# A change to a kernel

A Trainium2 kernel in Tile for eight cores. Each change is traced through the code before it is run; then its result is given, and at the end why.

## The inputs

From the reference program:

~~~python
kernel_name = 'mk_early_fusion_d1_tok_img1024_r4_94bd29'
~~~

The reference program's inputs, by name, type and shape, before any split over the cores:

~~~text
x: bfloat16 [32, 3, 96, 96]
txt: bfloat16 [32, 32, 256]
L0_tok_W: bfloat16 [256, 768]
L0_tok_b: bfloat16 [256]
L0_tok_pos_embd: bfloat16 [1, 36, 256]
L0_attn_Wqkv: bfloat16 [768, 256]
L0_attn_Wg: bfloat16 [16, 256]
L0_attn_bg: bfloat16 [16]
L0_attn_Wb: bfloat16 [16, 256]
L0_attn_bb: bfloat16 [16]
L0_attn_Wout: bfloat16 [256, 256]
L0_ffn_router_w: bfloat16 [256, 8]
L0_ffn_w1: bfloat16 [8, 256, 256]
L0_ffn_w2: bfloat16 [8, 256, 256]
L0_ffn_shared_gate_up: bfloat16 [256, 512]
L0_ffn_shared_down: bfloat16 [256, 256]
L0_ffn_shared_gate_w: bfloat16 [256, 1]
~~~

## The kernel

This version passes the check below. Parts that the changes do not touch are left out, as marked.

~~~python
# ... lines 1 to 3 stand in the diff
from concourse import mybir
from concourse.replica_groups import get_cc_xor_peer_info
BF = mybir.dt.bfloat16
F32 = mybir.dt.float32
ACT = mybir.ActivationFunctionType
ALU = mybir.AluOpType
AX = mybir.AxisListType
ENG = mybir.EngineType
L = 18
# ... lines 13 to 15 left out
def input_shard_spec():
    batch = ("core_a", "core_b", "hbm")
    return {"x": (batch, None, None, None), "txt": (batch, None, None)}
def _constants():
    p = np.arange(128)
    q, s = p // 32, p % 32
    same = q[:, None] == q[None, :]
    ok = s < L
    t = np.arange(L)
    le = (s[:, None] <= t[None, :]) & ok[:, None]
# ... lines 26 to 42 left out
    pieces["pad"] = np.tile(s >= 16, (128, 1))
    pieces["big"] = np.tile(np.where(np.arange(32) < 16, 30000.0, 0.0), (128, 1))
# ... lines 45 to 48 left out
    bf = np.concatenate([np.asarray(a, np.float32) for a in pieces.values()], axis=1)
    r4 = (p // 16) % 4
    f = np.concatenate([r4[:, None] == np.arange(4)[None, :], r4[:, None] == (np.arange(64) // 16)[None, :]], axis=1)
    return bf.astype(ml_dtypes.bfloat16), cols, f.astype(np.float32)
def kernel(tc, ins, outs):
    nc = tc.nc
    out = outs[0]
    PSUM = bass.MemoryType.PSUM
    V, S, G, T = nc.vector, nc.scalar, nc.gpsimd, nc.tensor
    def dump(name, ap):
        if name in DUMPS:
            nc.sync.dma_start(out=DUMPS[name][tuple(slice(0, n) for n in ap.shape)], in_=ap)
# ... lines 61 to 69 stand in the diff
        xr = wp.tile([72, 1536], BF, name="xr")
        cb = wp.tile([128, cb_np.shape[1]], BF, name="cb")
        cf = wp.tile([128, cf_np.shape[1]], F32, name="cf")
        Wq = wp.tile([128, 6, 256], BF, name="Wq")
        Wgb = wp.tile([32, 256], BF, name="Wgb")
        posb = wp.tile([37, 256], BF, name="posb")
        txt = wp.tile([128, 256], BF, name="txt")
        gbias = wp.tile([1, 32], BF, name="gbias")
        Wo = wp.tile([128, 2, 256], BF, name="Wo")
        w1 = wp.tile([128, 8, 2, 256], BF, name="w1")
        w2 = wp.tile([128, 8, 2, 256], BF, name="w2")
        sgu = wp.tile([128, 2, 512], BF, name="sgu")
        sdn = wp.tile([128, 2, 256], BF, name="sdn")
        rw = wp.tile([128, 2, 9], BF, name="rw")
        xd = ins["x"]
        def load_x(eng, c):
            eng.dma_start(out=xr[24 * c:24 * c + 24, :], in_=xd[:, c].rearrange("b (h y) x -> b h (y x)", h=6))
        nc.scalar.dma_start(out=cb[:, 0:128], in_=cb_d[:, 0:128])
# ... lines 88 to 97 stand in the diff
        nc.gpsimd.dma_start(out=Wgb[16:32, :], in_=ins["L0_attn_Wb"][:, :])
        nc.gpsimd.dma_start(out=gbias[:, 0:16], in_=ins["L0_attn_bg"][None, :])
        nc.gpsimd.dma_start(out=gbias[:, 16:32], in_=ins["L0_attn_bb"][None, :])
        nc.gpsimd.dma_start(out=cf[:], in_=cf_d[:, :])
        nc.sync.dma_start(out=Wo[:], in_=ins["L0_attn_Wout"][:, :].rearrange("(a p) f -> p a f", p=128))
        nc.sync.dma_start(out=rw[:, :, 0:8], in_=ins["L0_ffn_router_w"][:, :].rearrange("(a p) e -> p a e", p=128))
        nc.sync.dma_start(out=rw[:, :, 8:9], in_=ins["L0_ffn_shared_gate_w"][:, :].rearrange("(a p) e -> p a e", p=128))
        nc.sync.dma_start(out=sgu[:], in_=ins["L0_ffn_shared_gate_up"][:, :].rearrange("(a p) f -> p a f", p=128))
        nc.sync.dma_start(out=sdn[:], in_=ins["L0_ffn_shared_down"][:, :].rearrange("(a p) f -> p a f", p=128))
# ... lines 107 to 140 stand in the diff
        Tb = tl([128, L, 2, 32], BF, "Tb")
        TTd = tl([128, 64, 128], BF, "TTd")
        G.memset(Tb[:].rearrange("p a b s -> p (a b s)").bitcast(F32), 0.0)
        G.memset(Tf[:, 0], 0.0)
        G.memset(Tf[:, :, :, 17:18], 0.0)
        KkB = tl([128, 4, 3, 256], BF, "KkB")
        TTc = tl([128, 64, 16], BF, "TTc")
# ... lines 148 to 168 stand in the diff
                    T.transpose(xp[half][:, 72 * w:72 * w + 72], xw[:, w, 128 * half:128 * half + 128], ident[0:72, 0:72])
            for half in range(2):
                for c in range(2):
# ... lines 172 to 387 stand in the diff
                lo, hi = groups[g]
                S.copy(Tb[:, lo:hi, :, 0:L], Tf[:, lo:hi])
                t_ps = pt(BF)
                for t in range(lo, hi):
                    for rows in R2:
                        T.transpose(t_ps[rows, 64 * (t - lo):64 * (t - lo) + 64], Tb[rows, t].rearrange("p b s -> p (b s)"), ident[rows, rows])
                tv = t_ps[:, 0:64 * (hi - lo)].rearrange("p (t u) -> p t u", u=64)
                if g < 3:
                    S.copy(TTc[:, :, lo:hi].rearrange("p u t -> p t u"), tv)
                    return
                for b in range(4):
                    rows = slice(32 * b, 32 * b + 32)
                    V.tensor_copy(TTd[rows, :, 32 * b:32 * b + 16], TTc[rows])
                    S.copy(TTd[rows, :, 32 * b + lo:32 * b + hi].rearrange("p u t -> p t u"), tv[rows])
            for s in range(1, 17):
                n = 17 - s
                for b in range(2):
                    pv = prod[:, b, 0:n, 0:s]
                    V.tensor_tensor(out=pv, in0=Tf[:, s + 1:L, b, s:s + 1].to_broadcast([128, n, s]),
                                    in1=Tf[:, s:s + 1, b, 0:s].to_broadcast([128, n, s]), op=ALU.mult)
                for b in range(2):
                    pv = prod[:, b, 0:n, 0:s]
# ... lines 410 to 423 stand in the diff
        MQ = tl([128, 2, 4, 256], BF, "MQ")
        QeT = tl([128, 3, 2, 128], BF, "QeT")
        OT = tl([128, 2, 272], BF, "OT")
        B4 = [slice(32 * b, 32 * b + 32) for b in range(4)]
        with tc.tile_pool(name="ps4", bufs=1, space=PSUM, reuse_waits="tile") as ps:
            pt = lambda i, dt=F32: ps.tile([128, 512 if dt == F32 else 1024], dt, tag="b%d" % i, name="b%d" % i)
            def apply(bank, k, lhs, rhs, start):
                bv = bank[:, :].rearrange("p (w c f) -> p w c f", w=2, c=4)
# ... lines 432 to 435 left out
            for k in range(4):
                v_ps = pt(k)
# ... lines 438 to 443 stand in the diff
            Rb = lambda c, ht: (yp if c == 1 else xp)[ht][:, 0:256].rearrange("p (b f) -> p b f", b=4)
            Pb = lambda c, ht: (xp if c == 1 else yp)[ht][:, 256:512].rearrange("p (b f) -> p b f", b=4)
            def outer(c, ht, w, stop):
                for q in range(2):
                    for b in range(4):
                        fs = slice(128 * ht + 64 * q, 128 * ht + 64 * q + 64)
                        kk, vw = KkB[:, b, c, fs], VW[:, w, c, fs]
                        o = (Pb if w else Rb)(c, ht)[H2[q], b, :]
                        T.matmul(o, lhsT=vw if w else kk, rhs=kk if w else vw, start=stop or b == 0, stop=stop)
            hmask = cf[:, 4:68].unsqueeze(1).to_broadcast([128, 4, 64])
            def state(c, ht):
                V.tensor_tensor(out=Sb[:, c, :, ht, :], in0=Rb(c, ht), in1=hmask, op=ALU.mult)
            def trans(c, ht):
                a = (c - 1) * 2 + ht
                V.tensor_tensor(out=Pm[:, :, a, :], in0=Pb(c, ht), in1=GI[:, :, a, :], op=ALU.add)
            def chain(c, ht):
                for b in range(4):
                    for rows in H2:
# ... lines 462 to 468 left out
            def flip(ht, qi, oi, eng):
                qe_ps = pt(qi)
                o_ps[ht] = pt(oi)
                fs = slice(128 * ht, 128 * ht + 128)
                for c in range(3):
                    T.matmul(qe_ps[:, 128 * c:128 * c + 128], lhsT=Qg[:, c + 1, fs], rhs=ident, start=c == 0, stop=False)
                for c in range(3):
                    T.matmul(qe_ps[:, 128 * c:128 * c + 128], lhsT=MQ[:, 1, c + 1, fs], rhs=ident, start=False, stop=c == 2)
                eng(QeT[:, :, ht, :], qe_ps[:, 0:384].rearrange("p (c s) -> p c s", c=3))
                for c in range(4):
                    T.matmul(o_ps[ht][:, 128 * c:128 * c + 128], lhsT=MQ[:, 0, c, 128 * ht:128 * ht + 128], rhs=ident, start=c == 0, stop=False)
            def read(ht, c):
                for b in range(4):
                    for rows in H2:
                        T.matmul(o_ps[ht][rows, 128 * c + 32 * b:128 * c + 32 * b + 32], lhsT=Sb[rows, c - 1, b, ht, :],
                                 rhs=QeT[rows, c - 1, ht, 32 * b:32 * b + 32], start=False, stop=(c == 3 and b == 3))
            def collect(ht):
                ov = OT[:, ht, :].rearrange("p (b t) -> p b t", b=4)
# ... lines 487 to 493 stand in the diff
                state(0, ht)
                trans(1, ht)
                outer(2, ht, 1, True)
                outer(1, ht, 0, False)
            mo(0, 0, S.copy)
            for ht in range(2):
                chain(1, ht)
# ... lines 501 to 506 stand in the diff
                chain(2, ht)
                state(2, ht)
            mo(3, 3, S.copy)
            flip(0, 0, 1, V.tensor_copy)
            flip(1, 2, 3, S.copy)
# ... lines 512 to 517 left out
        with tc.tile_pool(name="ps5", bufs=1, space=PSUM, reuse_waits="tile") as ps:
            h2 = tl([128, 3, 256], F32, "h2")
            G.memset(h2[:, 2, :], 0.0)
# ... lines 521 to 524 left out
            hT = tl([128, 2, 384], BF, "hT")
            ut = lambda dt=F32: ps.tile([128, 2, 512 if dt == F32 else 1024], dt, tag="u", name="u", bufs=2)
# ... lines 527 to 535 stand in the diff
                for ht in range(2):
                    T.matmul(pj[j][0:n, :], lhsT=OT[:, ht, 128 * j:128 * j + n], rhs=WoT[:, ht, :], start=ht == 0, stop=ht == 1)
                V.tensor_tensor(out=h2[0:n, j, :], in0=pj[j][0:n, :], in1=hdn[0:n, j, :], op=ALU.add)
            for j in range(3):
                V.bn_stats(out=st2[:, j, :], in_=h2[:, j, :])
            for j in range(3):
                V.bn_aggr(out=mv2[:, j, :], in_=st2[:, j, :])
            dump("h2", h2[:])
# ... lines 544 to 550 stand in the diff
            for j in (0, 2, 1):
                for ft in range(2):
                    T.transpose(x_ps[:, ft, 128 * j:128 * j + 128], xn2[:, j, 128 * ft:128 * ft + 128], ident)
            for ft in range(2):
                (S.copy if ft else V.tensor_copy)(hT[:, ft, :], x_ps[:, ft, 0:384])
# ... lines 556 to 561 left out
            def up(lt_of):
                u = ut()
                for fo in range(2):
                    for ft in range(2):
                        T.matmul(u[:, fo, 0:N], lhsT=lt_of(ft, fo), rhs=hT[:, ft, 0:N], start=ft == 0, stop=ft == 1)
                return u
            def first(e):
                u = up((lambda ft, fo: sgu[:, ft, 128 * fo:128 * fo + 128]) if e == 8 else (lambda ft, fo: w1[:, e, ft, 128 * fo:128 * fo + 128]))
                S.activation(hsb[:, e], u[:, :, 0:N], ACT.Silu)
            def second(e):
                c_ps = ct()
                for j in range(3):
                    T.matmul(c_ps[:, 128 * j:128 * j + NT[j]], lhsT=cw[:, j, e:e + 1].to_broadcast([128, 128]), rhs=ident[:, 0:NT[j]], start=True, stop=True)
                V.tensor_tensor(out=hsb[:, e], in0=hsb[:, e], in1=c_ps[:, 0:N].unsqueeze(1).to_broadcast([128, 2, N]), op=ALU.mult)
            def third(e, j):
                for fo in range(2):
                    wd = sdn[:, fo, :] if e == 8 else w2[:, e, fo, :]
                    f0, f1 = e == order[0] and fo == 0, e == order[-1] and fo == 1
                    if j < 2:
                        T.matmul(y_ps[j], lhsT=hsb[:, e, fo, 128 * j:128 * j + 128], rhs=wd, start=f0, stop=f1 and j == 1)
# ... lines 582 to 588 stand in the diff
                    T.matmul(l_ps[:, 16 * j:16 * j + 9], lhsT=hT[:, ft, 128 * j:128 * j + 128], rhs=rw[:, ft, :], start=ft == 0, stop=ft == 1)
            m8 = tl([128, 3, 8], F32, "m8")
            dl = tl([128, 3, 9], F32, "dl")
            den = tl([128, 3, 8], F32, "den")
            sel = tl([128, 3, 8], F32, "sel")
# ... lines 594 to 598 left out
            V.tensor_tensor(out=dl[:, :, 0:8], in0=m8[:, :, 0:1].to_broadcast([128, 3, 8]), in1=lg[:, :, 0:8], op=ALU.subtract)
            V.tensor_copy(dl[:, :, 8:9], lg[:, :, 8:9])
            first(8)
            S.activation(dl[:], dl[:], ACT.Tanh, scale=0.5)
            u = up(lambda ft, fo: sgu[:, ft, 256 + 128 * fo:384 + 128 * fo])
            V.tensor_tensor(out=sel[:], in0=lg[:, :, 0:8], in1=m8[:, :, 1:2].to_broadcast([128, 3, 8]), op=ALU.is_ge)
            V.tensor_scalar(out=den[:], in0=dl[:, :, 0:8], scalar1=1.0, scalar2=None, op0=ALU.add)
# ... lines 606 to 663 left out
~~~

## The check

Each version is built for the chip and then run in the instruction-level simulator with its race detector on. The run must end, and the outputs must be finite and agree with the reference within bounds. A version can fail by a data race, a semaphore race, a deadlock, NaN or inf, wrong values, a read of memory that it has not written, or a refusal by the build. The simulator fills memory that was never written with NaN and refuses most reads of bytes that still belong to an earlier tile. Tile gives a tile its slot at its first write; tiles of one tag take their slots in the order in which the code first writes them, while other ready work may be reordered; a deadlock over slots is found when the kernel is built. The race detector takes semaphore waits and drains, with what follows from them, as order. Queue order serves between TensorE's matmuls and transposes, except in the row-tile case below; on another engine it does not order a compute instruction's write after an earlier compute instruction's read, whatever the distance. It also counts as data races, when nothing orders them, two engines on one PSUM bank and 32-partition quadrant, reads included; two matmuls from different row tiles of one tiling mode into one bank and quadrant; and two Pool instructions in which different Q7 cores both read or both write the same 16 partitions, the cores being counted from each operand's start partition. A wait on an engine's compute instruction covers its earlier compute instructions. Most reads of SBUF or PSUM bytes last written under another tensor's name are refused, padding included.

## Change 1, to the kernel above

~~~diff
--- before.py
+++ after.py
@@ -1,3 +1,4 @@
+import contextlib
 import numpy as np
 import ml_dtypes
 import concourse.bass as bass
@@ -61,9 +62,9 @@
     cb_np, cc, cf_np = _constants()
     cb_d = nc.inline_tensor(cb_np, name="const_bf")
     cf_d = nc.inline_tensor(cf_np, name="const_f")
-    with tc.tile_pool(name="w", bufs=1) as wp, tc.tile_pool(name="a", bufs=1) as ap_, \
+    with contextlib.ExitStack() as es, tc.tile_pool(name="w", bufs=1) as wp, tc.tile_pool(name="a", bufs=1) as ap_, \
             tc.tile_pool(name="dr", bufs=1, space=bass.MemoryType.DRAM) as drp, \
-            tc.manual_schedule(engines={ENG.PE, ENG.Activation}):
+            tc.manual_schedule(engines={ENG.PE, ENG.Activation, ENG.DVE, ENG.Pool}):
         tl = lambda shape, dt, name: ap_.tile(shape, dt, name=name)
         S.preload_act_table_set("natural_log_exp_and_others")
         Wsb = wp.tile([128, 2, 768], BF, name="Wsb")
@@ -88,10 +89,10 @@
         nc.sync.dma_start(out=Wsb[:], in_=ins["L0_tok_W"][:, :].rearrange("(a p) f -> p a f", p=128))
         load_x(nc.scalar, 0)
         load_x(nc.sync, 1)
-        load_x(nc.scalar, 2)
+        load_x(nc.gpsimd, 2)
         nc.sync.dma_start(out=cb[:, 128:], in_=cb_d[:, 128:])
-        nc.scalar.dma_start(out=txt[:], in_=ins["txt"][:, :, :].rearrange("b t f -> (b t) f"))
-        nc.sync.dma_start(out=Wq[:], in_=ins["L0_attn_Wqkv"][:, :].rearrange("(a p) f -> p a f", p=128))
+        nc.scalar.dma_start(out=Wq[:], in_=ins["L0_attn_Wqkv"][:, :].rearrange("(a p) f -> p a f", p=128))
+        nc.sync.dma_start(out=txt[:], in_=ins["txt"][:, :, :].rearrange("b t f -> (b t) f"))
         nc.gpsimd.dma_start(out=posb[0:36, :], in_=ins["L0_tok_pos_embd"][0])
         nc.gpsimd.dma_start(out=posb[36:37, :], in_=ins["L0_tok_b"][None, :])
         nc.gpsimd.dma_start(out=Wgb[0:16, :], in_=ins["L0_attn_Wg"][:, :])
@@ -107,34 +108,42 @@
         for g in range(2):
             nc.sync.dma_start(out=w1[:, 4 * g:4 * g + 4], in_=ins["L0_ffn_w1"][4 * g:4 * g + 4].rearrange("e (a p) f -> p e a f", p=128))
             nc.sync.dma_start(out=w2[:, 4 * g:4 * g + 4], in_=ins["L0_ffn_w2"][4 * g:4 * g + 4].rearrange("e (a p) f -> p e a f", p=128))
+        zero = wp.tile([128, 2], BF, name="zero")
+        V.memset(zero[:], 0.0)
+        def heat(bank, n):
+            for i in range(n):
+                T.matmul(bank[:, 0:512], lhsT=zero[:, 0:1].to_broadcast([128, 128]), rhs=zero[:, 0:1].to_broadcast([128, 512]), start=True, stop=True)
         C = lambda n: cb[:, cc[n][0]:cc[n][1]]
         ident = C("ident")
         ones = wp.tile([1, 128], BF, name="ones")
         V.memset(ones[:], 1.0)
-        bias_t = wp.tile([128, 2], F32, name="bias_t")
+        bias_t = wp.tile([128, 3], F32, name="bias_t")
         V.memset(bias_t[:, 0:1], 1e-5)
-        V.memset(bias_t[:, 1:2], float(10 * np.log(2.0)))
-        eps_b, ln2_b = bias_t[:, 0:1], bias_t[:, 1:2]
+        V.memset(bias_t[:, 1:2], float(20 * np.log(2.0)))
+        V.memset(bias_t[:, 2:3], float(2.0 ** -60))
+        eps_b, ln2_b, tiny_b = bias_t[:, 0:1], bias_t[:, 1:2], bias_t[:, 2:3]
+        LOW = float(40 * np.log(2.0) - 24 * np.log(10.0))
         xT = tl([128, 2, 2, 3, 128], BF, "xT")
         V.memset(xT[:], 0.0)
         h = wp.tile([128, 4, 256], F32, name="h")
         hd = drp.tile([272, 256], F32, name="hd")
         hdn = wp.tile([128, 3, 256], F32, name="hdn")
-        KQ = tl([128, 4, 2, 256], BF, "KQ")
-        Vv = tl([128, 4, 256], BF, "Vv")
-        KT = tl([128, 2, 16 * L + 32], BF, "KT")
-        G.memset(KT[:].rearrange("p a s -> p (a s)").bitcast(F32), 0.0)
+        raw = tl([128, 2, 2, 16 * L], BF, "raw")
+        RQ = tl([128, 2, 16 * L], BF, "RQ")
         KQm = tl([128, 2, 8, 16, L], BF, "KQm")
-        rn = tl([128, 2, 4, 16], F32, "rn")
+        rn = tl([128, 4, 16], F32, "rn")
         la = tl([128, 64], BF, "la")
         beta = tl([128, 4, 16], F32, "beta")
-        nbt = tl([128, 4, 16], F32, "nbt")
+        brn = tl([128, 4, 16], F32, "brn")
+        nbr = tl([128, 4, 16], F32, "nbr")
+        nrn = tl([128, 4, 16], F32, "nrn")
         nb = tl([128, 64], BF, "nb")
         WoT = wp.tile([128, 2, 256], BF, name="WoT")
         un = lambda t_: t_.rearrange("p (h c r) -> p c h r", c=4, r=4)
         na = lambda t_: t_.rearrange("p c (h r) -> p c h r", r=4)
-        sq = tl([128, 4, 4, 4, 32], BF, "sq")
+        sq = tl([128, 2, 4, 4, 32], BF, "sq")
         G.memset(sq[:].rearrange("p a c b s -> p (a c b s)").bitcast(F32), 0.0)
+        sqq = tl([128, 2, 16 * L], BF, "sqq")
         MT = tl([128, 64, L], BF, "MT")
         MTd = tl([128, 64, 128], BF, "MTd")
         Tf = tl([128, L, 2, L], F32, "Tf")
@@ -148,21 +157,25 @@
         G.memset(KkB[:].rearrange("p b c f -> p (b c f)").bitcast(F32), 0.0)
         G.memset(TTd[:].rearrange("p u t -> p (u t)").bitcast(F32), 0.0)
         G.memset(MTd[:].rearrange("p u t -> p (u t)").bitcast(F32), 0.0)
-        with tc.tile_pool(name="ps1", bufs=8, space=PSUM) as ps:
+        psB = es.enter_context(tc.tile_pool(name="psB", bufs=2, space=PSUM, reuse_waits="tile"))
+        pb = lambda dt=F32: psB.tile([128, 512 if dt == F32 else 1024], dt, tag="e", name="e")
+        with tc.tile_pool(name="ps1", bufs=6, space=PSUM) as ps:
             pt = lambda dt=F32: ps.tile([128, 512 if dt == F32 else 1024], dt, tag="b", name="b")
+            hot = pb()
+            heat(hot, 6)
             WT = wp.tile([128, 6, 256], BF, name="WT")
+            xw = tl([72, 6, 256], BF, "xw")
+            xin = xr[:].rearrange("p (y w x) -> p w y x", y=16, w=6)
+            for g in range(3):
+                (V.tensor_copy if g < 2 else S.copy)(xw[:, 2 * g:2 * g + 2].rearrange("p w (y x) -> p w y x", y=16), xin[:, 2 * g:2 * g + 2])
             for half in range(2):
-                w_ps = pt(BF)
+                w_ps = (pt if half else pb)(BF)
                 for kk in range(3):
                     for et in range(2):
                         o = kk * 256 + et * 128
                         k = 3 * half + kk
                         T.transpose(w_ps[:, o:o + 128], Wsb[:, et, 128 * k:128 * k + 128], ident)
                 (S.copy if half else V.tensor_copy)(WT[:, 3 * half:3 * half + 3, :].rearrange("p a f -> p (a f)"), w_ps[:, 0:768])
-            xw = tl([72, 6, 256], BF, "xw")
-            xin = xr[:].rearrange("p (y w x) -> p w y x", y=16, w=6)
-            for g in range(3):
-                (V.tensor_copy if g < 2 else S.copy)(xw[:, 2 * g:2 * g + 2].rearrange("p w (y x) -> p w y x", y=16), xin[:, 2 * g:2 * g + 2])
             xp = [pt(BF), pt(BF)]
             for w in range(6):
                 for half in range(2):
@@ -172,216 +185,245 @@
                     iv = xp[half][:, 0:432].rearrange("p (w a g h) -> p a g h w", w=6, a=12, g=2)[:, :, c]
                     ov = xT[:, half, c].rearrange("p k (b s) -> p (k b) s", b=4)[:, :, 0:18].rearrange("p a (h w) -> p a h w", h=3)
                     (S.copy if half else V.tensor_copy)(ov, iv)
-            hp_ = [pt() for c in range(4)]
-            for c in (2, 3):
-                T.matmul(hp_[c][:, 0:256], lhsT=C("sel%d" % c), rhs=txt[:], start=True, stop=True)
-            for c in (0, 1):
-                T.matmul(hp_[c][:, 0:256], lhsT=C("sel%d" % c)[0:37, :], rhs=posb[:], start=True, stop=False)
-                for k in range(6):
-                    T.matmul(hp_[c][:, 0:256], lhsT=xT[:, k % 2, c, k // 2, :], rhs=WT[:, k, :], start=False, stop=k == 5)
+            h23 = pt()
+            hp_ = [pt()[:, 0:256], pt()[:, 0:256], h23[:, 0:256], h23[:, 256:512]]
+            WqT = wp.tile([128, 2, 800], BF, name="WqT")
+            def turn_w(ft):
+                q_ps = (pt if ft else pb)(BF)
+                fs = slice(128 * ft, 128 * ft + 128)
+                T.transpose(q_ps[:, 0:32], Wgb[:, fs], ident[0:32, 0:32])
+                for a, dst in ((2, 32), (3, 160), (0, 288), (1, 416), (4, 544), (5, 672)):
+                    T.transpose(q_ps[:, dst:dst + 128], Wq[:, a, fs], ident)
+                return lambda: (V.tensor_copy if ft else S.copy)(WqT[:, ft, :], q_ps[:, 0:800])
             st = tl([128, 4, 6], F32, "st")
             mv = tl([128, 4, 2], F32, "mv")
             rstd = tl([128, 4], F32, "rstd")
             nmr = tl([128, 4], F32, "nmr")
             xn = tl([128, 4, 256], BF, "xn")
             xnT = tl([128, 2, 4, 128], BF, "xnT")
-            for cp in ((2, 3), (0, 1)):
-                for c in cp:
-                    V.bn_stats(out=st[:, c, :], in_=hp_[c][:, 0:256])
-                    V.bn_aggr(out=mv[:, c, :], in_=st[:, c, :])
-                cs = slice(cp[0], cp[0] + 2)
+            def stats(c):
+                V.bn_stats(out=st[:, c, :], in_=hp_[c])
+                V.bn_aggr(out=mv[:, c, :], in_=st[:, c, :])
+            def scales(c0):
+                cs = slice(c0, c0 + 2)
                 S.activation(rstd[:, cs], mv[:, cs, 1], ACT.Ln, bias=eps_b)
                 S.activation(rstd[:, cs], rstd[:, cs], ACT.Exp, scale=-0.5)
-                c0, c1 = cp
+            def norm(c0):
+                c1 = c0 + 1
                 V.scalar_tensor_tensor(out=nmr[:, c1:c1 + 1], in0=mv[:, c1, 0:1], scalar=-1.0, in1=rstd[:, c1:c1 + 1], op0=ALU.mult, op1=ALU.mult)
-                V.tensor_scalar(out=xn[:, c0, :], in0=hp_[c0][:, 0:256], scalar1=mv[:, c0, 0:1], scalar2=rstd[:, c0:c0 + 1], op0=ALU.subtract, op1=ALU.mult)
-                S.activation(xn[:, c1, :], hp_[c1][:, 0:256], ACT.Identity, scale=rstd[:, c1:c1 + 1], bias=nmr[:, c1:c1 + 1])
-                if cp[0] == 2:
-                    WqT = wp.tile([128, 2, 800], BF, name="WqT")
-                    for ft in range(2):
-                        q_ps = pt(BF)
-                        fs = slice(128 * ft, 128 * ft + 128)
-                        T.transpose(q_ps[:, 0:32], Wgb[:, fs], ident[0:32, 0:32])
-                        for a, dst in ((2, 32), (3, 160), (0, 288), (1, 416), (4, 544), (5, 672)):
-                            T.transpose(q_ps[:, dst:dst + 128], Wq[:, a, fs], ident)
-                        (V.tensor_copy if ft else S.copy)(WqT[:, ft, :], q_ps[:, 0:800])
+                V.tensor_scalar(out=xn[:, c0, :], in0=hp_[c0], scalar1=mv[:, c0, 0:1], scalar2=rstd[:, c0:c0 + 1], op0=ALU.subtract, op1=ALU.mult)
+                S.activation(xn[:, c1, :], hp_[c1], ACT.Identity, scale=rstd[:, c1:c1 + 1], bias=nmr[:, c1:c1 + 1])
+            def embed(c):
+                T.matmul(hp_[c], lhsT=C("sel%d" % c)[0:37, :], rhs=posb[:], start=True, stop=False)
+                for k in range(6):
+                    T.matmul(hp_[c], lhsT=xT[:, k % 2, c, k // 2, :], rhs=WT[:, k, :], start=False, stop=k == 5)
+            def turn(cp):
+                cs = slice(cp[0], cp[0] + 2)
                 x_ps = [pt(BF), pt(BF)]
                 for c in cp:
                     for ft in range(2):
                         T.transpose(x_ps[ft][:, 128 * (c % 2):128 * (c % 2) + 128], xn[:, c, 128 * ft:128 * ft + 128], ident)
+                def flush():
+                    for ft in range(2):
+                        (V.tensor_copy if ft else S.copy)(xnT[:, ft, cs, :].rearrange("p c s -> p (c s)"), x_ps[ft][:, 0:256])
+                return flush
+            embed(0)
+            turn_w(0)()
+            embed(1)
+            stats(0)
+            stats(1)
+            scales(0)
+            for c in (2, 3):
+                T.matmul(hp_[c], lhsT=C("sel%d" % c), rhs=txt[:], start=True, stop=True)
+            wq1 = turn_w(1)
+            stats(2)
+            norm(0)
+            stats(3)
+            scales(2)
+            wq1()
+            heat(hot, 4)
+            flush = turn((0, 1))
+            norm(2)
+            flush()
+            V.tensor_copy(h[:, 0, :], hp_[0])
+            S.copy(h[:, 2:4, :].rearrange("p c f -> p (c f)"), h23[:, 0:512])
+            ga = pt()
+            T.matmul(ga[:, 0:128], lhsT=ones[:], rhs=gbias[:].unsqueeze(1).to_broadcast([1, 4, 32]), start=True, stop=False)
+            T.matmul(ga[:, 64:128], lhsT=C("pad")[0:1, :], rhs=C("big")[0:1, :].unsqueeze(1).to_broadcast([1, 2, 32]), start=False, stop=False)
+            heat(hot, 6)
+            turn((2, 3))()
+            V.tensor_copy(h[:, 1, :], hp_[1])
+            for c in range(4):
                 for ft in range(2):
-                    (V.tensor_copy if ft else S.copy)(xnT[:, ft, cs, :].rearrange("p c s -> p (c s)"), x_ps[ft][:, 0:256])
-            raw = tl([128, 4, 16 * L], BF, "raw")
-            for i in (0, 2, 1, 3):
-                f_ps = pt()
-                for ft in range(2):
-                    T.matmul(f_ps[:, 0:288], lhsT=WqT[:, ft, 32 + 128 * i:160 + 128 * i],
-                             rhs=xnT[:, ft].rearrange("p c (b s) -> p c b s", b=4)[:, :, :, 0:L], start=ft == 0, stop=ft == 1)
-                rv = raw[:, i, :].rearrange("p (a s) -> p a s", s=L)
-                sv = sq[:, i].rearrange("p c b s -> p (c b) s")[:, :, 0:L]
-                S.copy(raw[:, i, :], f_ps[:, 0:288])
-                V.tensor_tensor(out=sv, in0=rv, in1=rv, op=ALU.mult)
-            ga = pt()
-            for c in range(4):
-                T.matmul(ga[:, 32 * c:32 * c + 32], lhsT=ones[:], rhs=gbias[:], start=True, stop=False)
-                if c >= 2:
-                    T.matmul(ga[:, 32 * c:32 * c + 32], lhsT=C("pad")[0:1, :], rhs=C("big")[0:1, :], start=False, stop=False)
-                for ft in range(2):
-                    T.matmul(ga[:, 32 * c:32 * c + 32], lhsT=xnT[:, ft, c, :], rhs=WqT[:, ft, 0:32], start=False, stop=ft == 1)
-            gv = ga[:, 0:128].rearrange("p (c g) -> p c g", c=4)
-            ab = tl([128, 64], F32, "ab")
-            mn = tl([128, 64], F32, "mn")
-            eb = tl([128, 4, 16], F32, "eb")
-            S.activation(un(ab[:]), na(gv[:, :, 0:16]), ACT.Abs)
-            S.activation(eb[:], gv[:, :, 16:32], ACT.Exp, scale=-1.0)
-            V.tensor_scalar(out=un(mn[:]), in0=na(gv[:, :, 0:16]), scalar1=0.0, scalar2=None, op0=ALU.min)
-            S.activation(ab[:], ab[:], ACT.Exp, scale=-1.0)
-            S.activation(ab[:], ab[:], ACT.Ln, bias=1.0)
-            s4 = pt()
-            for i in range(4):
-                T.matmul(s4[32 * i:32 * i + 32, 0:288], lhsT=C("headsum"), rhs=sq[:, i, :, :, 0:L], start=True, stop=True)
-            rf = tl([128, 288], F32, "rf")
-            rb = tl([128, 288], BF, "rb")
-            V.tensor_scalar(out=rf[:], in0=s4[:, 0:288], scalar1=1e-24, scalar2=float(2 ** 20), op0=ALU.max, op1=ALU.mult)
-            V.tensor_tensor(out=la[:], in0=mn[:], in1=ab[:], op=ALU.subtract)
-            S.activation(rf[:], rf[:], ACT.Ln)
-            S.activation(rb[:], rf[:], ACT.Exp, scale=-0.5, bias=ln2_b)
-            for c in range(4):
-                S.copy(h[:, c, :], hp_[c][:, 0:256])
+                    T.matmul(ga[:, 32 * c:32 * c + 32], lhsT=xnT[:, ft, c, :], rhs=WqT[:, ft, 0:32], start=False, stop=c == 3 and ft == 1)
             for b in range(4):
                 nc.sync.dma_start(out=hd[68 * b:68 * b + 36].rearrange("(c t) f -> t c f", c=2), in_=h[32 * b:32 * b + 18, 0:2, :])
                 nc.sync.dma_start(out=hd[68 * b + 36:68 * b + 68].rearrange("(c t) f -> t c f", c=2), in_=h[32 * b:32 * b + 16, 2:4, :])
             nc.sync.dma_start(out=hdn[:, 0:2, :], in_=hd[0:256].rearrange("(j p) f -> p j f", p=128))
             nc.sync.dma_start(out=hdn[0:16, 2, :], in_=hd[256:272])
+            f_ps = [None] * 4
+            for i in (0, 2, 1, 3):
+                f_ps[i] = pt()
+                for ft in range(2):
+                    T.matmul(f_ps[i][:, 0:288], lhsT=WqT[:, ft, 32 + 128 * i:160 + 128 * i],
+                             rhs=xnT[:, ft].rearrange("p c (b s) -> p c b s", b=4)[:, :, :, 0:L], start=ft == 0, stop=ft == 1)
+            gv = ga[:, 0:128].rearrange("p (c g) -> p c g", c=4)
+            ab = tl([128, 64], F32, "ab")
+            mn = tl([128, 64], F32, "mn")
+            eb = tl([128, 4, 16], F32, "eb")
             D = tl([128, 64, L], BF, "D")
             r1 = tl([128, 64, L], BF, "r1")
-            for g in range(4):
+            def decay(g, eng):
                 us = slice(16 * g, 16 * g + 16)
-                (G if g % 2 else V).tensor_tensor(out=r1[:, us, :], in0=la[:, us].unsqueeze(2).to_broadcast([128, 16, L]),
-                                                  in1=C("le").unsqueeze(1).to_broadcast([128, 16, L]), op=ALU.mult)
-            n_ps = pt()
-            for c in range(4):
-                for i in range(4):
-                    o = 64 * (i // 2) + 16 * c + 8 * (i % 2)
-                    T.matmul(n_ps[:, o:o + 8], lhsT=sq[:, i, c].rearrange("p b s -> p (b s)"), rhs=C("headsum")[:, 0:8], start=True, stop=True)
-            rnf = rn[:].rearrange("p a c h -> p (a c h)")
-            r_ps = [None] * 4
-            for i in (0, 2, 1, 3):
-                r_ps[i] = pt()
-                T.matmul(r_ps[i][:, 0:288], lhsT=C("spread")[32 * i:32 * i + 32, :], rhs=rb[32 * i:32 * i + 32, :], start=True, stop=True)
-            for i in (0, 2, 1, 3):
-                kq, ht = i // 2, i % 2
-                dst = KT[:, ht, 0:288] if kq == 0 else raw[:, i, :]
-                V.tensor_tensor(out=dst, in0=raw[:, i, :], in1=r_ps[i][:, 0:288], op=ALU.mult)
-                for r in range(4):
-                    o = KQm[:, ht, 2 * r + kq].rearrange("p a s -> p (a s)")
-                    if r < 3:
-                        V.tensor_scalar(out=o, in0=dst, scalar1=cf[:, r:r + 1], scalar2=None, op0=ALU.mult)
-                    else:
-                        S.activation(o, dst, ACT.Identity, scale=cf[:, r:r + 1])
-            e_ps = [None] * 4
-            for g in range(4):
-                e_ps[g] = pt()
-                T.matmul(e_ps[g][:, 0:288], lhsT=ident, rhs=C("neg").unsqueeze(1).to_broadcast([128, 16, L]), start=True, stop=False)
-                T.matmul(e_ps[g][:, 0:288], lhsT=C("later"), rhs=r1[:, 16 * g:16 * g + 16, :].rearrange("p u t -> p (u t)"), start=False, stop=True)
-                S.activation(D[:, 16 * g:16 * g + 16, :].rearrange("p u t -> p (u t)"), e_ps[g][:, 0:288], ACT.Exp)
-            g_ps = pt()
-            T.matmul(g_ps[:, 0:64], lhsT=C("upto"), rhs=la[:], start=True, stop=True)
-            T.matmul(g_ps[:, 64:128], lhsT=C("later"), rhs=la[:], start=True, stop=True)
+                eng.tensor_tensor(out=r1[:, us, :], in0=la[:, us].unsqueeze(2).to_broadcast([128, 16, L]),
+                                  in1=C("le").unsqueeze(1).to_broadcast([128, 16, L]), op=ALU.mult)
+            def masks(ht, r):
+                V.tensor_scalar(out=KQm[:, ht, 2 * r:2 * r + 2].rearrange("p k a s -> p (k a s)"), in0=raw[:, ht].rearrange("p k s -> p (k s)"),
+                                scalar1=cf[:, r:r + 1], scalar2=None, op0=ALU.mult)
+            def square(ht):
+                rv = raw[:, ht, 0].rearrange("p (a s) -> p a s", s=L)
+                S.activation(sq[:, ht].rearrange("p c b s -> p (c b) s")[:, :, 0:L], rv, ACT.Square)
+            S.activation(un(ab[:]), na(gv[:, :, 0:16]), ACT.Abs)
+            V.tensor_scalar(out=un(mn[:]), in0=na(gv[:, :, 0:16]), scalar1=0.0, scalar2=None, op0=ALU.min)
+            S.activation(ab[:], ab[:], ACT.Exp, scale=-1.0)
+            S.activation(ab[:], ab[:], ACT.Ln, bias=1.0)
+            V.tensor_copy(raw[:, 0, 0], f_ps[0][:, 0:288])
+            S.copy(raw[:, 0, 1], f_ps[2][:, 0:288])
+            V.tensor_tensor(out=la[:], in0=mn[:], in1=ab[:], op=ALU.subtract)
+            S.activation(eb[:], gv[:, :, 16:32], ACT.Exp, scale=-1.0)
+            decay(0, V)
+            decay(1, G)
+            for r in range(4):
+                masks(0, r)
+            S.copy(raw[:, 1, 0], f_ps[1][:, 0:288])
+            S.copy(raw[:, 1, 1], f_ps[3][:, 0:288])
+            for g in (2, 3):
+                decay(g, G)
             lax = tl([128, 2, 16, 16], BF, "lax")
             for c in range(2):
                 G.tensor_copy(lax[:, c].rearrange("p (h r) d -> p h r d", r=4),
                               la[:].rearrange("p (h c r) -> p h c r", c=4, r=4)[:, :, c + 1, :].unsqueeze(3).to_broadcast([128, 4, 4, 16]))
             for ht in range(2):
-                for c in range(2):
-                    o = 128 + 8 * ht + 4 * c
-                    T.matmul(g_ps[:, o:o + 4], lhsT=lax[:, c, 8 * ht:8 * ht + 8, :].rearrange("p h d -> p (h d)"), rhs=C("quad"), start=True, stop=True)
-            V.tensor_scalar(out=rnf, in0=n_ps[:, 0:128], scalar1=1e-24, scalar2=float(2 ** 20), op0=ALU.max, op1=ALU.mult)
-            S.activation(rnf, rnf, ACT.Ln)
-            S.activation(rnf, rnf, ACT.Exp, scale=-0.5, bias=ln2_b)
-            ps_ = tl([128, 2, 4, 16], F32, "ps_")
-            Gam = tl([128, 2, 2, 4], F32, "Gam")
-            for i in range(2):
-                S.activation(na(ps_[:, i]), un(g_ps[:, 64 * i:64 * i + 64]), ACT.Exp)
-            S.activation(Gam[:].rearrange("p a c b -> p (a c b)"), g_ps[:, 128:144], ACT.Exp)
-        AT = tl([128, 64, L], BF, "AT")
+                G.tensor_tensor(out=sqq[:, ht], in0=raw[:, ht, 1], in1=raw[:, ht, 1], op=ALU.mult)
+        AT = tl([128, L, 64], BF, "AT")
         X = tl([128, 2, 4, 256], BF, "X")
         Kk = tl([128, 4, 256], BF, "Kk")
         Qg = tl([128, 4, 256], BF, "Qg")
+        ps_ = tl([128, 2, 4, 16], F32, "ps_")
+        Gam = tl([128, 2, 2, 4], F32, "Gam")
+        s1 = tl([128, 2, 4, 16], F32, "s1")
         with tc.tile_pool(name="ps2", bufs=2, space=PSUM, reuse_waits="tile") as ps:
-            qt = lambda: ps.tile([128, 4, 512], F32, tag="q", name="q")
-            ks = []
-            for ht in range(2):
-                k_ps = qt()
-                ks.append(k_ps)
+            def scores(ht):
+                k_ps = ks[ht]
                 for c in range(4):
                     for b in range(4):
                         for q in range(2):
                             rows = slice(64 * q, 64 * q + 64)
                             o = (c * 4 + b) * L
-                            T.matmul(k_ps[32 * b:32 * b + 32, 2 * q + c // 2, 144 * (c % 2):144 * (c % 2) + 144], lhsT=KT[rows, ht, o:o + 32],
+                            bank, col = (q, 144 * c) if c < 3 else (2, 144 * q)
+                            T.matmul(k_ps[32 * b:32 * b + 32, bank, col:col + 144], lhsT=raw[rows, ht].rearrange("p k s -> p (k s)")[:, o:o + 32],
                                      rhs=KQm[rows, ht, :, 4 * c + b, :], start=True, stop=True)
-            for kq in range(2):
-                for ht in range(2):
-                    hs = slice(32 * ht, 32 * ht + 32)
-                    g4 = lambda t_: t_.rearrange("p (a u) t -> p a u t", a=4)
-                    kv = ks[ht][:, :, 0:288].rearrange("p a (u k t) -> p a u k t", k=2, t=L)[:, :, :, kq, :]
-                    o = MT[:, hs, :] if kq else AT[:, hs, :]
-                    V.tensor_tensor(out=g4(o), in0=kv, in1=g4(D[:, hs, :]), op=ALU.mult)
-                if kq == 0:
-                    V.tensor_scalar(out=beta[:], in0=eb[:], scalar1=1.0, scalar2=None, op0=ALU.add)
-                    V.reciprocal(out=beta[:], in_=beta[:])
-                    V.tensor_scalar(out=nbt[:], in0=beta[:], scalar1=-1.0, scalar2=None, op0=ALU.mult)
-                    V.tensor_scalar(out=un(nb[:]), in0=na(beta[:]), scalar1=-1.0, scalar2=None, op0=ALU.mult)
-        with tc.tile_pool(name="ps3", bufs=8, space=PSUM, reuse_waits="tile") as ps:
+            def decayed(ht, kq):
+                o = (MT[:] if kq else AT[:].rearrange("p t u -> p u t"))[:, 32 * ht:32 * ht + 32, :].rearrange("p (q u) t -> p q u t", q=2)
+                d = D[:, 32 * ht:32 * ht + 32, :].rearrange("p (q u) t -> p q u t", q=2)
+                k1 = ks[ht][:, 0:2, 0:432].rearrange("p q (u k t) -> p q u k t", k=2, t=L)[:, :, :, kq, :]
+                k2 = ks[ht][:, 2, 0:288].rearrange("p (q u k t) -> p q u k t", q=2, k=2, t=L)[:, :, :, kq, :]
+                V.tensor_tensor(out=o[:, :, 0:12], in0=k1, in1=d[:, :, 0:12], op=ALU.mult)
+                V.tensor_tensor(out=o[:, :, 12:16], in0=k2, in1=d[:, :, 12:16], op=ALU.mult)
+            def exponents(g):
+                e_ps = pb()
+                T.matmul(e_ps[:, 0:288], lhsT=ident, rhs=C("neg").unsqueeze(1).to_broadcast([128, 16, L]), start=True, stop=False)
+                T.matmul(e_ps[:, 0:288], lhsT=C("later"), rhs=r1[:, 16 * g:16 * g + 16, :].rearrange("p u t -> p (u t)"), start=False, stop=True)
+                S.activation(D[:, 16 * g:16 * g + 16, :].rearrange("p u t -> p (u t)"), e_ps[:, 0:288], ACT.Exp)
+                return e_ps
+            ks = [ps.tile([128, 3, 512], F32, tag="q", name="q") for ht in range(2)]
+            exponents(0)
+            exponents(1)
+            square(0)
+            square(1)
+            heat(ks[1][:, 2], 2)
+            scores(0)
+            heat(ks[1][:, 2], 1)
+            for r in range(4):
+                masks(1, r)
+            exponents(2)
+            e3 = exponents(3)
+            scores(1)
+            n_ps, g_ps = e3[:, 288:352], e3[:, 352:496]
+            S.activation(beta[:], eb[:], ACT.Ln, bias=1.0)
+            S.activation(beta[:], beta[:], ACT.Exp, scale=-1.0)
+            for c in range(4):
+                for i in range(2):
+                    o = 16 * c + 8 * i
+                    T.matmul(n_ps[:, o:o + 8], lhsT=sq[:, i, c].rearrange("p b s -> p (b s)"), rhs=C("headsum")[:, 0:8], start=True, stop=True)
+            decayed(0, 0)
+            rnf = rn[:].rearrange("p c h -> p (c h)")
+            decayed(1, 0)
+            S.activation(rnf, n_ps, ACT.Ln, scale=float(2 ** 40), bias=tiny_b)
+            G.tensor_scalar(out=rnf, in0=rnf, scalar1=LOW, scalar2=None, op0=ALU.max)
+            S.activation(rnf, rnf, ACT.Exp, scale=-0.5, bias=ln2_b)
+            S.activation(nrn[:], rn[:], ACT.Identity, scale=-1.0)
+            T.matmul(g_ps[:, 0:64], lhsT=C("upto"), rhs=la[:], start=True, stop=True)
+            T.matmul(g_ps[:, 64:128], lhsT=C("later"), rhs=la[:], start=True, stop=True)
+            G.tensor_tensor(out=brn[:], in0=beta[:], in1=rn[:], op=ALU.mult)
+            G.tensor_tensor(out=un(nb[:]), in0=na(brn[:]), in1=na(nrn[:]), op=ALU.mult)
+            G.tensor_tensor(out=nbr[:], in0=brn[:], in1=nrn[:], op=ALU.mult)
+            for ht in range(2):
+                for c in range(2):
+                    o = 128 + 8 * ht + 4 * c
+                    T.matmul(g_ps[:, o:o + 4], lhsT=lax[:, c, 8 * ht:8 * ht + 8, :].rearrange("p h d -> p (h d)"), rhs=C("quad"), start=True, stop=True)
+            for i in range(2):
+                S.activation(na(ps_[:, i]), un(g_ps[:, 64 * i:64 * i + 64]), ACT.Exp)
+            S.activation(Gam[:].rearrange("p a c b -> p (a c b)"), g_ps[:, 128:144], ACT.Exp)
+            a0, a1 = pb()[:, 0:504].rearrange("p (t b s) -> p t b s", b=2, s=L), pb()[:, 0:144].rearrange("p (t b s) -> p t b s", b=2, s=L)
+            R2 = [slice(64 * bh, 64 * bh + 64) for bh in range(2)]
+            for t in range(1, L + 1):
+                for rows in R2:
+                    o = a0[rows, t - 1] if t < 15 else a1[rows, t - 15]
+                    T.matmul(o, lhsT=AT[rows, t, :] if t < L else nb[rows, :], rhs=ident[rows, rows].rearrange("p (b s) -> p b s", b=2)[:, :, 0:L], start=True, stop=True)
+            decayed(0, 1)
+            decayed(1, 1)
+        with tc.tile_pool(name="ps3", bufs=2, space=PSUM, reuse_waits="tile") as ps:
             pt = lambda dt=F32: ps.tile([128, 512 if dt == F32 else 1024], dt, tag="b", name="b")
             bT = tl([128, 2, 17], F32, "bT")
-            a1, a0 = pt(BF), pt(BF)
-            for b in range(4):
-                V.tensor_copy(MTd[32 * b:32 * b + 32, :, 32 * b:32 * b + L], MT[32 * b:32 * b + 32])
-            R2 = [slice(64 * bh, 64 * bh + 64) for bh in range(2)]
-            for rows in R2:
-                T.transpose(a1[rows, 64:128], nb[rows, :], ident[rows, rows])
-            for t in range(1, L):
-                for rows in R2:
-                    o = a0[rows, 64 * (t - 1):64 * t] if t < 17 else a1[rows, 0:64]
-                    T.transpose(o, AT[rows, :, t], ident[rows, rows])
-            S.copy(bT[:], a1[:, 64:128].rearrange("p (b s) -> p b s", b=2)[:, :, 1:L])
+            def place(b, hs=slice(0, 64), eng=S.copy):
+                eng(MTd[32 * b:32 * b + 32, hs, 32 * b:32 * b + L], MT[32 * b:32 * b + 32, hs])
+            place(0, slice(0, 32))
+            S.copy(bT[:], a1[:, 3, :, 1:L])
+            place(1, slice(0, 32))
             bTv = bT[:].rearrange("p b t -> p t b").unsqueeze(3)
-            V.tensor_tensor(out=Tf[:, 1:17, :, 0:17], in0=a0[:, :].rearrange("p (t b s) -> p t b s", t=16, b=2)[:, :, :, 0:17],
-                            in1=bTv[:, 0:16].to_broadcast([128, 16, 2, 17]), op=ALU.mult)
-            V.tensor_tensor(out=Tf[:, 17, :, 0:17], in0=a1[:, 0:64].rearrange("p (b s) -> p b s", b=2)[:, :, 0:17],
-                            in1=bTv[:, 16].to_broadcast([128, 2, 17]), op=ALU.mult)
+            for lo, hi, src in ((1, 15, a0), (15, 18, a1)):
+                V.tensor_tensor(out=Tf[:, lo:hi, :, 0:17], in0=src[:, 0:hi - lo, :, 0:17], in1=bTv[:, lo - 1:hi - 1].to_broadcast([128, hi - lo, 2, 17]), op=ALU.mult)
             Tfl = Tf[:].rearrange("p t b j -> p (t b j)")
             for b in range(2):
                 V.memset(Tfl[:, 18 * b:18 * b + 37 * 17 + 1:37], 1.0)
+            KQV = tl([128, 4, 768], BF, "KQV")
             def proj(c):
-                a_ps, b_ps = pt(), pt()
-                for ft in range(2):
-                    T.matmul(a_ps[:, 0:512], lhsT=xnT[:, ft, c, :], rhs=WqT[:, ft, 32:544], start=ft == 0, stop=ft == 1)
-                for ft in range(2):
-                    T.matmul(b_ps[:, 0:256], lhsT=xnT[:, ft, c, :], rhs=WqT[:, ft, 544:800], start=ft == 0, stop=ft == 1)
-                S.copy(KQ[:, c].rearrange("p k f -> p (k f)"), a_ps[:, 0:512])
-                S.copy(Vv[:, c, :], b_ps[:, 0:256])
-            s1 = tl([128, 3, 4, 16], F32, "s1")
-            G.tensor_tensor(out=s1[:, 1], in0=ps_[:, 0], in1=rn[:, 0], op=ALU.mult)
-            G.tensor_tensor(out=s1[:, 1], in0=s1[:, 1], in1=nbt[:], op=ALU.mult)
-            G.tensor_tensor(out=s1[:, 0], in0=ps_[:, 1], in1=rn[:, 0], op=ALU.mult)
-            G.tensor_tensor(out=s1[:, 2], in0=ps_[:, 0], in1=rn[:, 1], op=ALU.mult)
+                a_ps = ps.tile([128, 2, 512], F32, tag="a", name="a", bufs=2).rearrange("p a f -> p (a f)")
+                for n0, n1 in ((0, 512), (512, 768)):
+                    for ft in range(2):
+                        T.matmul(a_ps[:, n0:n1], lhsT=xnT[:, ft, c, :], rhs=WqT[:, ft, 32 + n0:32 + n1], start=ft == 0, stop=ft == 1)
+                S.copy(KQV[:, c], a_ps[:, 0:768])
+            G.tensor_tensor(out=s1[:, 1], in0=ps_[:, 0], in1=nbr[:], op=ALU.mult)
             GI = tl([128, 4, 4, 64], F32, "GI")
             for a in range(4):
                 G.tensor_tensor(out=GI[:, :, a, :], in0=C("eye").unsqueeze(1).to_broadcast([128, 4, 64]),
                                 in1=Gam[:, a % 2, a // 2, :].unsqueeze(2).to_broadcast([128, 4, 64]), op=ALU.mult)
             bc = lambda a: a.unsqueeze(2).to_broadcast([128, 16, 16])
             hv = lambda t_: t_.rearrange("p (h d) -> p h d", d=16)
-            for c in range(4):
+            def scaled(c):
                 proj(c)
                 if c < 3:
-                    G.tensor_tensor(out=hv(Kk[:, c]), in0=hv(KQ[:, c, 0]), in1=bc(s1[:, 0, c]), op=ALU.mult)
-                G.tensor_tensor(out=hv(X[:, 1, c]), in0=hv(KQ[:, c, 0]), in1=bc(s1[:, 1, c]), op=ALU.mult)
-                G.tensor_tensor(out=hv(X[:, 0, c]), in0=hv(Vv[:, c]), in1=bc(beta[:, c]), op=ALU.mult)
-            for c in range(1, 4):
-                G.tensor_tensor(out=hv(Qg[:, c]), in0=hv(KQ[:, c, 1]), in1=bc(s1[:, 2, c]), op=ALU.mult)
+                    G.tensor_tensor(out=hv(Kk[:, c]), in0=hv(KQV[:, c, 0:256]), in1=bc(ps_[:, 1, c]), op=ALU.mult)
+                G.tensor_tensor(out=hv(X[:, 1, c]), in0=hv(KQV[:, c, 0:256]), in1=bc(s1[:, 1, c]), op=ALU.mult)
+                G.tensor_tensor(out=hv(X[:, 0, c]), in0=hv(KQV[:, c, 512:768]), in1=bc(brn[:, c]), op=ALU.mult)
+            rf = tl([64, 288], F32, "rf")
+            rb = tl([64, 288], BF, "rb")
+            scaled(0)
+            scaled(1)
+            s4 = pt()
+            for i in range(2):
+                T.matmul(s4[32 * i:32 * i + 32, 0:288], lhsT=C("headsum"), rhs=sqq[:, i], start=True, stop=True)
             prod = tl([128, 2, 16, 17], F32, "prod")
             groups = ((0, 6), (6, 12), (12, 16), (16, 18))
             def back(g):
@@ -410,14 +452,22 @@
                     V.tensor_tensor(out=Tf[:, s + 1:L, b, 0:s], in0=Tf[:, s + 1:L, b, 0:s], in1=pv, op=ALU.add)
                 if s in (4, 10, 14, 16):
                     back((4, 10, 14, 16).index(s))
-                if s >= 11 and s < 15:
-                    rows = slice(32 * (s - 11), 32 * (s - 11) + 32)
-                    V.tensor_copy(KkB[rows, s - 11].rearrange("p c f -> p (c f)"), Kk[rows, 0:3].rearrange("p c f -> p (c f)"))
+                if s == 4:
+                    S.activation(rf[:], s4[0:64, 0:288], ACT.Ln, scale=float(2 ** 40), bias=tiny_b[0:64])
+                    G.tensor_scalar(out=rf[:], in0=rf[:], scalar1=LOW, scalar2=None, op0=ALU.max)
+                    scaled(2)
+                    scaled(3)
+                    for b in range(4):
+                        rows = slice(32 * b, 32 * b + 32)
+                        G.tensor_copy(KkB[rows, b].rearrange("p c f -> p (c f)"), Kk[rows, 0:3].rearrange("p c f -> p (c f)"))
+            for c in range(1, 4):
+                G.tensor_tensor(out=hv(Qg[:, c]), in0=hv(KQV[:, c, 256:512]), in1=bc(ps_[:, 0, c]), op=ALU.mult)
             o_ps = pt(BF)
             for a in range(2):
                 for it in range(2):
                     T.transpose(o_ps[:, it * 256 + a * 128:it * 256 + a * 128 + 128], Wo[:, a, 128 * it:128 * it + 128], ident)
             V.tensor_copy(WoT[:].rearrange("p a f -> p (a f)"), o_ps[:, 0:512])
+        es.close()
         VW = tl([128, 2, 4, 256], BF, "VW")
         Pm = tl([128, 4, 4, 64], BF, "Pm")
         Sb = tl([128, 3, 4, 2, 64], BF, "Sb")
@@ -438,6 +488,11 @@
                 apply(v_ps, k, TTd, X, True)
                 o = VW[:, :, :, 64 * k:64 * k + 64].rearrange("p w c f -> p (w c) f")
                 (S.copy if k % 2 else V.tensor_copy)(o, v_ps[:, :].rearrange("p (a f) -> p a f", f=64))
+            place(2, eng=V.tensor_copy)
+            place(3, eng=V.tensor_copy)
+            place(0, slice(32, 64))
+            place(1, slice(32, 64))
+            S.activation(rb[:], rf[:], ACT.Exp, scale=-0.5, bias=ln2_b[0:64])
             xp = [ps.tile([128, 512], F32, tag="x%d" % ht, name="x%d" % ht) for ht in range(2)]
             yp = [ps.tile([128, 512], F32, tag="y%d" % ht, name="y%d" % ht) for ht in range(2)]
             H2 = [slice(0, 64), slice(64, 128)]
@@ -487,7 +542,8 @@
                 iv = o_ps[ht][:, :].rearrange("p (c b s) -> p c b s", c=4, b=4)
                 for c0, n in ((0, 18), (2, 16)):
                     o = ov[:, :, START[c0]:START[c0] + 2 * n].rearrange("p b (c s) -> p c b s", c=2)
-                    (S.copy if ht else V.tensor_copy)(o, iv[:, c0:c0 + 2, :, 0:n])
+                    q = RQ[:, ht].rearrange("p (c b s) -> p c b s", c=4, b=4)
+                    V.tensor_tensor(out=o, in0=iv[:, c0:c0 + 2, :, 0:n], in1=q[:, c0:c0 + 2, :, 0:n], op=ALU.mult)
             for ht in range(2):
                 outer(0, ht, 0, True)
                 outer(1, ht, 1, True)
@@ -501,6 +557,10 @@
                 state(1, ht)
                 trans(2, ht)
                 outer(2, ht, 0, False)
+            for i in range(2):
+                r_ps = pt(2 + i)
+                T.matmul(r_ps[:, 0:288], lhsT=C("spread")[32 * i:32 * i + 32, :], rhs=rb[32 * i:32 * i + 32, :], start=True, stop=True)
+                S.copy(RQ[:, i], r_ps[:, 0:288])
             mo(1, 1, S.copy)
             mo(2, 2, S.copy)
             for ht in range(2):
@@ -527,9 +587,6 @@
             ct = lambda: ps.tile([128, 512], F32, tag="c", name="c", bufs=2)
             yt = lambda j: ps.tile([128, 512], F32, tag="y%d" % j, name="y%d" % j)
             warm = ct()
-            def heat(n):
-                for i in range(n):
-                    T.matmul(warm[:, 0:512], lhsT=ident, rhs=WqT[:, 0, 0:512], start=True, stop=True)
             pj = [yt(0)[:, 0:256], yt(1)[:, 0:256], ct()[:, 0:256]]
             for j in range(3):
                 n = NT[j]
@@ -544,7 +601,7 @@
             S.activation(rs2[:], mv2[:, :, 1], ACT.Ln, bias=eps_b)
             S.activation(rs2[:], rs2[:], ACT.Exp, scale=-0.5)
             S.preload_act_table_set("silu_and_others")
-            heat(9)
+            heat(warm, 9)
             for j in (0, 2, 1):
                 V.tensor_scalar(out=xn2[:, j, :], in0=h2[:, j, :], scalar1=mv2[:, j, 0:1], scalar2=rs2[:, j:j + 1], op0=ALU.subtract, op1=ALU.mult)
             x_ps = ut(BF)
@@ -582,7 +639,7 @@
                     else:
                         for hf in range(2):
                             T.matmul(yT[:, 16 * hf:16 * hf + 16], lhsT=wd[:, 128 * hf:128 * hf + 128], rhs=hsb[:, e, fo, 256:272], start=False, stop=f1 and hf == 1)
-            heat(2)
+            heat(warm, 2)
             l_ps = ct()
             for j in range(3):
                 for ft in range(2):
~~~

### Trace

1. The hunks, in order.
 - Imports and pools: `contextlib` is added. `manual_schedule` now also lists DVE and Pool.
 - Loads: `load_x(.., 2)` moves to gpsimd, and `Wq` and `txt` swap queues.
 - Setup: `zero` and `heat(bank, n)` are added. `bias_t` grows to three columns, and `KT`, `KQ`, `Vv` give way to `raw` `[128,2,2,288]`, `RQ`, `sqq`, `brn`, `nbr`, `nrn`.
 - `ps1` drops to 6 banks and a new `psB` (tag "e", 2 banks) lives until `es.close()`. The tokenise, norm and gate code is reordered.
 - `ps2`: the score tile shrinks from `[128,4,512]` to `[128,3,512]`, with a new bank and column formula. `AT` becomes `[128,L,64]`.
 - `ps3`: tag "b" has 2 banks, and tag "a" is `[128,2,512]` with 2 buffers. `KkB` copies go to Pool, and `s4` feeds `rf`.
 - `ps4`: `place` calls, `rb`, `RQ`, and `collect` multiplies by `RQ`.
 - `ps5`: `heat` takes `warm`.

2. Do the banks fit? `psB` has 2 and `ps1` 6, which makes 8. In `ps2`, 2 buffers of 3 banks plus 2 make 8. In `ps3`, 2 + 2×2 + 2 = 8. `es.close()` comes before `ps4` opens. The space fits exactly.

3. Tag "e": can fixed PE order lock the slots? The first writes run `hot`, `w_ps` (half 0), `q_ps` (ft 0), `exponents(0)`, `exponents(1)`, `exponents(2)`, `e3`, `a0`, `a1`. `hot` stays live through `heat(hot, 6)` before `turn((2, 3))`. Meanwhile `q_ps` needs a slot, and `w_ps` has been freed by its copy to `WT`, which stands earlier on DVE. Slots come from a free pool, so `q_ps` takes that one. `exponents(0)` follows the S copy of `q_ps`, and `exponents(1)` follows the last `heat(hot, 6)`. `a1` is first written at `t=15`, after S has read `g_ps` out of `e3`. No cycle shows.

4. Tag "b" of `ps1`: `w_ps` (half 1), `xp` twice, `hp_[0]`, `hp_[1]` and `h23` make six. `q_ps` (ft 1) takes the freed `w_ps` bank, and `turn((0, 1))` takes the two `xp` banks, whose readers are the `xT` copies. `ga` takes the bank freed by `wq1()`. The second `turn` needs the first one's `flush()`, which is issued before it on S and DVE. Four `f_ps` tiles follow once `hp_[0]`, `hp_[1]`, `h23` and the `x_ps` banks are read out by earlier lines. This closes too.

5. Does `h23` lose data, now that two groups share a bank? `T.matmul(hp_[c], ... txt[:], start=True, stop=True)` is a single matmul per half, and `first_mm` clears bits, not data. The same holds for `n_ps` and `g_ps` inside `e3`. In `ga`, one start covers columns 0:128 and all the rest accumulate. These are sound.

6. The score matmuls. The lines are `rows = slice(64 * q, 64 * q + 64)`, `bank, col = (q, 144 * c) if c < 3 else (2, 144 * q)`, then output `k_ps[32 * b:32 * b + 32, bank, col:col + 144]`, with lhsT and rhs on `rows`.
 - c=0, b=0: q=0 writes bank 0 columns 0:144 from row tile 0; q=1 writes bank 1 columns 0:144 from row tile 64.
 - c=2, b=1: q=0 writes bank 0 columns 288:432; q=1 writes bank 1 columns 288:432. Each row tile still keeps its own bank.
 - c=3, b=0: q=0 writes bank 2 columns 0:144 on partitions 0:32 from rows 0:64. The very next matmul, q=1, writes bank 2 columns 144:288 on partitions 0:32 from rows 64:128.
 - c=3, b=3: the same pair falls on partitions 96:128 of bank 2.

7. Is the third plane one bank? A plane is 512 fp32, or 2 KiB, so plane 2 is exactly one bank, and both q values land in it in the same quadrant. The code before used `2 * q + c // 2`: banks 0 and 1 for q=0, banks 2 and 3 for q=1, never shared.

8. Does anything order the pair? Both contract over 64 rows into 32 output partitions, so the tiling mode is the same and the row tiles differ. The two matmuls are adjacent, with no other instruction between them. The Trainium skill's PSUM page says different row tiles may not access one bank at the same time, that software must keep them apart, and that such pairs raised the collision error or gave wrong sums. Disjoint columns do not help, since the conflict is by bank and quadrant. Tile gives two TensorE instructions queue order only, and the check does not accept that across row tiles of one tiling mode. The printed lines add no dependency or wait. The pair stands as a data race, four times per `scores` call.

9. Do other new matmuls repeat it? The `a0`/`a1` matmuls use `rows` for both input and output, so row tile 64 writes partitions 64:128, another quadrant. `s4` contracts all 128 rows. The `spread` matmuls take 32 rows each, but i=0 and i=1 go to separate tiles `pt(2)` and `pt(3)`. None repeats it.

10. Unwritten reads: lhsT `raw[...][:, o:o + 32]` reaches at most 270+32=302 of 576, so it enters the query half, which `S.copy(raw[:, 0, 1], ...)` or `S.copy(raw[:, 1, 1], ...)` wrote earlier. `decayed` reads 432 columns in banks 0 and 1 and 288 in bank 2, and all are written. `heat(ks[1][:, 2], ..)` touches bank 2 of the second buffer before its scores, with all 128 rows.

11. Pool: `KkB` copies with rows 32b start at the same partition on both operands, so core 0 serves partitions 32:48 for b=1. They read `Kk` from earlier Pool writes, and that dependency's wait covers the old memset. The four copies touch disjoint partitions. Pool operands are all in SBUF: `rnf` and `rf` are first evacuated by S.

12. Weighing: slots and banks close, and no operand is plainly illegal. The bank-2 pair in `scores(0)` is certain on every schedule, since nothing stands between its two matmuls. It is met in simulation well before any output comparison. The forecast is a PSUM data race between row tiles.

Verdict before the run: it fails with a data race (chance of passing: 7 in 100).

### Result

The version failed with a data race.

~~~text
concourse.bass_interp.WorkerRaceCondition: Worker process crashed during simulation: 1 (exit code 1), 2 (exit code 1), 3 (exit code 1), 4 (exit code 1), 5 (exit code 1), 6 (exit code 1), 7 (exit code 1), 8 (exit code 1)
Worker 1 raised bass_rust.PsumBankConflict: PSUM bank conflict (core 0): PE WRITE(q_399) and the earlier PE WRITE(q_399) both use PSUM bank 7, partitions 0-31, and nothing orders them: the earlier instruction is PE instruction #254 and engine PE is only synchronized with PE instructions through #192. PSUM collision: two Tensor Engine matmuls from different row tiles (stationary operands at SBUF partitions 0 and 64, tiling mode 64x32) write the same PSUM bank quadrant (partitions 0-31 and 0-31) without ordering. The PE array runs different row tiles of one tiling mode concurrently; on trn2 this [cut]
Prior Instruction I-437 :  PE Matmult out=[dt.float32@q_399_set+1024:[[1536, 32], [1, 144]]] in=[dt.bfloat16@KQm_159_set+216:[[4608, 64], [288, 8], [1, 18]], dt.bfloat16@raw_157_set+216:[[1152, 64], [1, 32]]] start_tensor_calc=True stop_tensor_calc=True tile_size=(64, 32) tile_position=(0, 0) ldweights=False  layer=timed_kernel
Current Instruction I-438 :  PE Matmult out=[dt.float32@q_399_set+1168:[[1536, 32], [1, 144]]] in=[dt.bfloat16@KQm_159_set+295128:[[4608, 64], [288, 8], [1, 18]], dt.bfloat16@raw_157_set+73944:[[1152, 64], [1, 32]]] start_tensor_calc=True stop_tensor_calc=True tile_size=(64, 32) tile_position=(64, 0) ldweights=False  layer=timed_kernel
Prior Instruction Traceback:
File "kernel.py", line 345, in kernel
scores(0)
File "kernel.py", line 324, in scores
T.matmul(k_ps[32 * b:32 * b + 32, bank, col:col + 144], lhsT=raw[rows, ht].rearrange("p k s -> p (k s)")[:, o:o + 32],
~~~

## Why change 1 failed

Another version passed the same check. Against the failing version (the hunks that bear on the fault; 2 others are left out):

~~~diff
--- before.py
+++ after.py
@@ -320,30 +320,36 @@
                         for q in range(2):
                             rows = slice(64 * q, 64 * q + 64)
                             o = (c * 4 + b) * L
-                            bank, col = (q, 144 * c) if c < 3 else (2, 144 * q)
-                            T.matmul(k_ps[32 * b:32 * b + 32, bank, col:col + 144], lhsT=raw[rows, ht].rearrange("p k s -> p (k s)")[:, o:o + 32],
+                            bank, col = (k_ps[:, q, :], 144 * c) if c < 3 else (kx[:, q, :], 144 * ht)
+                            T.matmul(bank[32 * b:32 * b + 32, col:col + 144], lhsT=raw[rows, ht].rearrange("p k s -> p (k s)")[:, o:o + 32],
                                      rhs=KQm[rows, ht, :, 4 * c + b, :], start=True, stop=True)
+            ut_ = lambda kq: MT[:] if kq else AT[:].rearrange("p t u -> p u t")
             def decayed(ht, kq):
-                o = (MT[:] if kq else AT[:].rearrange("p t u -> p u t"))[:, 32 * ht:32 * ht + 32, :].rearrange("p (q u) t -> p q u t", q=2)
+                o = ut_(kq)[:, 32 * ht:32 * ht + 32, :].rearrange("p (q u) t -> p q u t", q=2)
                 d = D[:, 32 * ht:32 * ht + 32, :].rearrange("p (q u) t -> p q u t", q=2)
                 k1 = ks[ht][:, 0:2, 0:432].rearrange("p q (u k t) -> p q u k t", k=2, t=L)[:, :, :, kq, :]
-                k2 = ks[ht][:, 2, 0:288].rearrange("p (q u k t) -> p q u k t", q=2, k=2, t=L)[:, :, :, kq, :]
                 V.tensor_tensor(out=o[:, :, 0:12], in0=k1, in1=d[:, :, 0:12], op=ALU.mult)
-                V.tensor_tensor(out=o[:, :, 12:16], in0=k2, in1=d[:, :, 12:16], op=ALU.mult)
+            def decayed_last(kq):
+                for ht in range(2):
+                    o = ut_(kq).rearrange("p (a q u) t -> p a q u t", a=2, q=2)[:, ht, :, 12:16]
+                    d = D[:].rearrange("p (a q u) t -> p a q u t", a=2, q=2)[:, ht, :, 12:16]
+                    k2 = kx[:, :, 0:288].rearrange("p q (a u k t) -> p a q u k t", a=2, k=2, t=L)[:, ht, :, :, kq, :]
+                    V.tensor_tensor(out=o, in0=k2, in1=d, op=ALU.mult)
             def exponents(g):
                 e_ps = pb()
                 T.matmul(e_ps[:, 0:288], lhsT=ident, rhs=C("neg").unsqueeze(1).to_broadcast([128, 16, L]), start=True, stop=False)
                 T.matmul(e_ps[:, 0:288], lhsT=C("later"), rhs=r1[:, 16 * g:16 * g + 16, :].rearrange("p u t -> p (u t)"), start=False, stop=True)
                 S.activation(D[:, 16 * g:16 * g + 16, :].rearrange("p u t -> p (u t)"), e_ps[:, 0:288], ACT.Exp)
                 return e_ps
-            ks = [ps.tile([128, 3, 512], F32, tag="q", name="q") for ht in range(2)]
+            ks = [ps.tile([128, 2, 512], F32, tag="q", name="q") for ht in range(2)]
+            kx = ps.tile([128, 2, 512], F32, tag="x", name="x", bufs=1)
             exponents(0)
             exponents(1)
             square(0)
             square(1)
-            heat(ks[1][:, 2], 2)
+            heat(ks[1][:, 0], 2)
             scores(0)
-            heat(ks[1][:, 2], 1)
+            heat(ks[1][:, 0], 1)
             for r in range(4):
                 masks(1, r)
             exponents(2)
~~~

In `scores`, `bank, col = (q, 144 * c) if c < 3 else (2, 144 * q)` sends both row halves of slab c=3 into plane 2 of one score tile. A plane is 512 fp32, which is 2 KiB and so one bank. For b=0 the q=0 matmul (I-437, stationary rows 0:64) writes columns 0:144 on partitions 0-31. The next one, I-438 (rows 64:128), writes columns 144:288 of the same partitions. The offsets agree: 1168 − 1024 = 144. The message names bank 7, tiling mode 64x32, row positions 0 and 64, and PE synchronized only through #192 while the earlier write is #254.

The deciding rule stands in the task's check, the message and the Trainium skill's PSUM page: queue order does not separate row tiles of one tiling mode that share a bank and quadrant.

The earlier kernel used `2 * q + c // 2`, so the halves never shared a bank. The repair restores this: `(k_ps[:, q, :], 144 * c) if c < 3 else (kx[:, q, :], 144 * ht)` shares the leftover bank between the two `ht` at one q, and `decayed_last` reads it. That cures the fault. The skill page measured such pairs on trn2 raising error 1004 at four or more columns per matmul, so the collision is to be expected on a chip at 144 columns; this kernel was not run on a chip.

The trace in hindsight. The forecast was right, and steps 6 to 8 decided it: they named the very pair of the message, c=3, b=0, q=0 then q=1 in plane 2.

Step 11 holds at "core 0 serves partitions 32:48 for b=1": the cores are counted from each operand's start partition, and the `KkB` rows there run from 32 to 64, so core 0 has 32:48 and core 1 has 48:64. Recounted, step 10's 270+32=302 of 576 holds, and so do the bank sums of step 2.

Steps 3 and 4 rest partly on slot release that the message does not show. The build did produce a program, so no slot deadlock was found in it. Whether the later stages were race-free is not settled by this run, since it stopped at the pair.

To carry over. When K=64 matmuls on two row halves are repacked into fewer PSUM banks, list bank and quadrant for each half at every loop index, the leftover slab included: disjoint columns in one bank do not separate row tiles.
